# Attention phase: the transposes of each query tile's weighted sums, spread over two steps of the tensor engine's schedule

A Trainium2 kernel in raw Bass, reviewed for correctness before it was run.

## The reference

~~~python
import numpy as np
import jax
import jax.numpy as jnp
def _softmax(x, axis=-1):
    return jax.nn.softmax(x, axis=axis)
def _gelu(x):
    return jax.nn.gelu(x, approximate=True)
def _silu(x):
    return jax.nn.silu(x)
def _sigmoid(x):
    return jax.nn.sigmoid(x)
def _layernorm(x, axis=-1, eps=1e-05):
    m = jnp.mean(x, axis=axis, keepdims=True)
    v = jnp.var(x, axis=axis, keepdims=True)
    return (x - m) / jnp.sqrt(v + eps)
def _scatter_add(tgt, idx, src, axis=0):
    return tgt.at[idx].add(src)
def _segment_sum(src, seg, n):
    return jax.ops.segment_sum(src, seg, n)
kernel_name = 'mk_seq_postln_d1_jaxref_r4_775450'
def setup_inputs(seed: int=0):
    np.random.seed(seed)
    _w = jnp.asarray
    def _L0_attn_setup():
        import math
        import jax, jax.numpy as jnp
        import numpy as np
        H = 16
        LAYER_POS = 12
        LAM_INIT = 0.8 - 0.6 * math.exp(-0.3 * (LAYER_POS - 1))
        LN_EPS = 1e-05
        def _heads(t, B, S, h, d):
            return t.reshape(B, S, h, d).transpose(0, 2, 1, 3)
        key = jax.random.key(seed)
        ks = jax.random.split(key, 12)
        B, S, E = (2, 512, 256)
        d = E // H
        w = 0.02
        return {'x': jax.random.normal(ks[0], (B, S, E), jnp.float32), 'Wq1': jax.random.normal(ks[1], (E, E), jnp.float32) * w, 'Wq2': jax.random.normal(ks[2], (E, E), jnp.float32) * w, 'Wk1': jax.random.normal(ks[3], (E, E), jnp.float32) * w, 'Wk2': jax.random.normal(ks[4], (E, E), jnp.float32) * w, 'Wv': jax.random.normal(ks[5], (E, 2 * E), jnp.float32) * w, 'Wo': jax.random.normal(ks[6], (2 * E, E), jnp.float32) * w, 'lq1': jax.random.normal(ks[7], (H, d), jnp.float32) * 0.1, 'lk1': jax.random.normal(ks[8], (H, d), jnp.float32) * 0.1, 'lq2': jax.random.normal(ks[9], (H, d), jnp.float32) * 0.1, 'lk2': jax.random.normal(ks[10], (H, d), jnp.float32) * 0.1}
    _L0_attn_in = _L0_attn_setup()
    def _L0_ffn_setup():
        import jax, jax.numpy as jnp
        import numpy as np
        D_IN, D_HID = (256, 1024)
        def _ternary(key, shape):
            return jax.random.randint(key, shape, -1, 2).astype(jnp.float32)
        def _tlin(x, w, s):
            return jnp.einsum('bsi,oi->bso', x, w) * s
        key = jax.random.key(seed)
        ks = jax.random.split(key, 12)
        inv = lambda fan: 1.0 / np.sqrt(fan).astype(np.float32)
        return {'x': jax.random.normal(ks[0], (4, 512, D_IN), dtype=jnp.float32), 'w1_w': _ternary(ks[1], (D_HID, D_IN)), 'w1_s': jax.random.uniform(ks[2], (D_HID,), dtype=jnp.float32) * inv(D_IN), 'w2_w': _ternary(ks[3], (D_HID, D_IN)), 'w2_s': jax.random.uniform(ks[4], (D_HID,), dtype=jnp.float32) * inv(D_IN), 'h1_w': _ternary(ks[5], (D_HID, D_HID)), 'h1_s': jax.random.uniform(ks[6], (D_HID,), dtype=jnp.float32) * inv(D_HID), 'h2_w': _ternary(ks[7], (D_HID, D_HID)), 'h2_s': jax.random.uniform(ks[8], (D_HID,), dtype=jnp.float32) * inv(D_HID), 'w3_w': _ternary(ks[9], (D_IN, D_HID)), 'w3_s': jax.random.uniform(ks[10], (D_IN,), dtype=jnp.float32) * inv(D_HID)}
    _L0_ffn_in = _L0_ffn_setup()
    _d = {'L0_attn_x': _L0_attn_in['x'], 'L0_attn_Wq1': _L0_attn_in['Wq1'], 'L0_attn_Wq2': _L0_attn_in['Wq2'], 'L0_attn_Wk1': _L0_attn_in['Wk1'], 'L0_attn_Wk2': _L0_attn_in['Wk2'], 'L0_attn_Wv': _L0_attn_in['Wv'], 'L0_attn_Wo': _L0_attn_in['Wo'], 'L0_attn_lq1': _L0_attn_in['lq1'], 'L0_attn_lk1': _L0_attn_in['lk1'], 'L0_attn_lq2': _L0_attn_in['lq2'], 'L0_attn_lk2': _L0_attn_in['lk2'], 'L0_ffn_w1_w': _L0_ffn_in['w1_w'], 'L0_ffn_w1_s': _L0_ffn_in['w1_s'], 'L0_ffn_w2_w': _L0_ffn_in['w2_w'], 'L0_ffn_w2_s': _L0_ffn_in['w2_s'], 'L0_ffn_h1_w': _L0_ffn_in['h1_w'], 'L0_ffn_h1_s': _L0_ffn_in['h1_s'], 'L0_ffn_h2_w': _L0_ffn_in['h2_w'], 'L0_ffn_h2_s': _L0_ffn_in['h2_s'], 'L0_ffn_w3_w': _L0_ffn_in['w3_w'], 'L0_ffn_w3_s': _L0_ffn_in['w3_s']}
    _x0 = _d['L0_attn_x']
    _d['L0_attn_x'] = jax.random.normal(jax.random.fold_in(jax.random.key(seed), 1), (2, 2048, 256), dtype=_x0.dtype)
    del _x0
    return _d
def reference(L0_attn_x, L0_attn_Wq1, L0_attn_Wq2, L0_attn_Wk1, L0_attn_Wk2, L0_attn_Wv, L0_attn_Wo, L0_attn_lq1, L0_attn_lk1, L0_attn_lq2, L0_attn_lk2, L0_ffn_w1_w, L0_ffn_w1_s, L0_ffn_w2_w, L0_ffn_w2_s, L0_ffn_h1_w, L0_ffn_h1_s, L0_ffn_h2_w, L0_ffn_h2_s, L0_ffn_w3_w, L0_ffn_w3_s):
    def _L0_attn_ref(x, Wq1, Wq2, Wk1, Wk2, Wv, Wo, lq1, lk1, lq2, lk2):
        import math
        import jax, jax.numpy as jnp
        import numpy as np
        H = 16
        LAYER_POS = 12
        LAM_INIT = 0.8 - 0.6 * math.exp(-0.3 * (LAYER_POS - 1))
        LN_EPS = 1e-05
        def _heads(t, B, S, h, d):
            return t.reshape(B, S, h, d).transpose(0, 2, 1, 3)
        B, S, E = x.shape
        d = E // H
        scale = 1.0 / math.sqrt(d)
        q1 = _heads(x @ Wq1, B, S, H, d)
        q2 = _heads(x @ Wq2, B, S, H, d)
        k1 = _heads(x @ Wk1, B, S, H, d)
        k2 = _heads(x @ Wk2, B, S, H, d)
        v = _heads(x @ Wv, B, S, H, 2 * d)
        causal = jnp.tril(jnp.ones((S, S), dtype=bool))
        neg_inf = jnp.float32(-jnp.inf)
        s1 = jnp.einsum('bhqd,bhkd->bhqk', q1, k1) * scale
        s2 = jnp.einsum('bhqd,bhkd->bhqk', q2, k2) * scale
        a1 = jax.nn.softmax(jnp.where(causal, s1, neg_inf), axis=-1)
        a2 = jax.nn.softmax(jnp.where(causal, s2, neg_inf), axis=-1)
        lam = jnp.exp(jnp.sum(lq1 * lk1, axis=-1)) - jnp.exp(jnp.sum(lq2 * lk2, axis=-1)) + LAM_INIT
        comb = a1 - lam[None, :, None, None] * a2
        out = jnp.einsum('bhqk,bhkv->bhqv', comb, v)
        mu = jnp.mean(out, axis=-1, keepdims=True)
        var = jnp.mean(jnp.square(out - mu), axis=-1, keepdims=True)
        normed = (out - mu) * jax.lax.rsqrt(var + LN_EPS)
        scaled = normed * (1.0 - LAM_INIT)
        merged = scaled.transpose(0, 2, 1, 3).reshape(B, S, 2 * E)
        return merged @ Wo
    def _L0_ffn_ref(x, w1_w, w1_s, w2_w, w2_s, h1_w, h1_s, h2_w, h2_s, w3_w, w3_s):
        import jax, jax.numpy as jnp
        import numpy as np
        D_IN, D_HID = (256, 1024)
        def _ternary(key, shape):
            return jax.random.randint(key, shape, -1, 2).astype(jnp.float32)
        def _tlin(x, w, s):
            return jnp.einsum('bsi,oi->bso', x, w) * s
        h = jax.nn.silu(_tlin(x, w1_w, w1_s)) * _tlin(x, w2_w, w2_s)
        h = jax.nn.gelu(_tlin(h, h1_w, h1_s), approximate=False)
        h = jax.nn.gelu(_tlin(h, h2_w, h2_s), approximate=False)
        return _tlin(h, w3_w, w3_s)
    x = L0_attn_x
    x = _layernorm(x + _L0_attn_ref(x, L0_attn_Wq1, L0_attn_Wq2, L0_attn_Wk1, L0_attn_Wk2, L0_attn_Wv, L0_attn_Wo, L0_attn_lq1, L0_attn_lk1, L0_attn_lq2, L0_attn_lk2), axis=-1)
    x = _layernorm(x + _L0_ffn_ref(x, L0_ffn_w1_w, L0_ffn_w1_s, L0_ffn_w2_w, L0_ffn_w2_s, L0_ffn_h1_w, L0_ffn_h1_s, L0_ffn_h2_w, L0_ffn_h2_s, L0_ffn_w3_w, L0_ffn_w3_s), axis=-1)
    return x
_drawn_inputs = setup_inputs
def setup_inputs(seed=0):
    import zlib
    import numpy as np
    out = dict(_drawn_inputs(seed))
    spreads = {}
    factors = {'L0_attn_lq1': 7.062,
     'L0_attn_lk1': 6.921,
     'L0_attn_lq2': 7.347,
     'L0_attn_lk2': 7.514,
     'L0_ffn_w1_w': 8.0,
     'L0_ffn_w1_s': 8.0,
     'L0_ffn_w2_w': 8.0,
     'L0_ffn_w2_s': 8.0,
     'L0_ffn_h1_w': 8.0,
     'L0_ffn_h1_s': 8.0,
     'L0_ffn_h2_w': 8.0,
     'L0_ffn_h2_s': 8.0,
     'L0_ffn_w3_w': 8.0,
     'L0_ffn_w3_s': 8.0}
    for name, (base, spread) in spreads.items():
        noise = np.random.default_rng([zlib.crc32(name.encode()), seed]).standard_normal(out[name].shape)
        drawn = base * np.exp(spread * noise) if base else spread * noise
        out[name] = jnp.asarray(drawn.astype(out[name].dtype))
    for name, factor in factors.items():
        out[name] = (out[name] * factor).astype(out[name].dtype)
    return out
~~~

## The kernel before

This version passed the check below.

Parts that the change does not touch are left out, as marked.

~~~python
import math
from contextlib import ExitStack
import concourse.bass as bass
from concourse import mybir
F32 = mybir.dt.float32
F32R = mybir.dt.float32r
BF16 = mybir.dt.bfloat16
I32 = mybir.dt.int32
ACT = mybir.ActivationFunctionType
ALU = mybir.AluOpType
AXIS = mybir.AxisListType
BATCH, SEQ, EMBED = 2, 2048, 256
HEADS, HEAD_DIM = 16, 16
VALUE_DIM = 2 * HEAD_DIM
HIDDEN = 1024
TOKENS = BATCH * SEQ
PARTS = 128
TILE = 512
SUBS = TILE // PARTS
TILES = TOKENS // TILE
BLOCKS = TOKENS // PARTS
EC = EMBED // PARTS
HC = HIDDEN // PARTS
VC = HEADS * VALUE_DIM // PARTS
KEY_BLOCKS = SEQ // PARTS
QUERY_TILES = SEQ // TILE
SCALE = 1.0 / math.sqrt(HEAD_DIM)
LAM_INIT = 0.8 - 0.6 * math.exp(-0.3 * (12 - 1))
LN_EPS = 1e-5
LOWEST = -3.0e38
PARTS_KEPT = 2
SCORE_ROWS = 3 * HEAD_DIM
SHIFT_ROWS = 2
STACK_ROWS = SCORE_ROWS + SHIFT_ROWS
HALF_ROWS = 64
ONES_ROW = 32
KINDS = ("q1", "q2", "k1", "k2")
CHUNK = HIDDEN
FFN_CHUNKS = {"w1t": (0, 2), "w2t": (2, 4), "h1t": (4, 12), "h2t": (12, 20), "w3t": (20, 22)}
CHUNKS = 22
EARLY_CHUNKS = 7
LAYERS = 2 * HC
SAFE_BOUND = 30.0
BOUND_MARGIN = 1.02
# ... lines 45 to 48 left out
def layer_kernel(nc, x, xt, wqk, wv, wo, lq1, lk1, lq2, lk2, ffn, scales, s3, out):
    qk_raw = nc.dram_tensor("qk_raw", (2, EMBED, 2, TOKENS), F32, kind="Internal").ap()
    values = nc.dram_tensor("values", (HEADS, PARTS, BLOCKS, VALUE_DIM), F32, kind="Internal").ap()
    shift = nc.dram_tensor("shift", (SHIFT_ROWS, HEADS, 2, TOKENS), F32, kind="Internal").ap()
    ones = nc.dram_tensor("ones", (HALF_ROWS - SCORE_ROWS, TOKENS), F32, kind="Internal").ap()
    diffs = nc.dram_tensor("diffs", (BLOCKS, PARTS, HEADS, VALUE_DIM), F32, kind="Internal").ap()
    with ExitStack() as ctx:
        def sb(name, shape, dt=F32):
            return ctx.enter_context(nc.sbuf_tensor(name, shape, dt))
# ... lines 58 to 71 left out
        with ExitStack() as weights:
            whole = weights.enter_context(nc.sbuf_tensor("ffn_r", [PARTS, CHUNKS, CHUNK], F32R))
# ... lines 74 to 85 left out
class Room:
# ... lines 87 to 92 left out
    def sb(self, name, shape, dt=F32):
        return self.ctx.enter_context(self.nc.sbuf_tensor(f"{self.phase}_{name}", shape, dt))
    def twins(self, name, shape):
        with self.nc.sbuf_tensor(f"{self.phase}_{name}_raw", shape, F32) as raw:
            pass
        return raw, self.sb(name, shape, F32R)
    def ps(self, name, shape):
        return self.ctx.enter_context(self.nc.psum_tensor(f"{self.phase}_{name}", shape, F32))
    def sem(self, name):
        return self.ctx.enter_context(self.nc.semaphore(f"{self.phase}_{name}"))
# ... lines 103 to 107 left out
def project_phase(nc, keep, rounded, heads, xt_in, wqk_in, wv_in, lam_in, ffn, ffn_s, qk_raw, values, shift, ones, later_credits):
    scales, s3 = ffn_s
    M_TILES = len(KINDS) * EC
    BANKS = 4
    COPIES = 6
    STAGES = 2
    PASSES = [(0, 0), (1, 0), (0, 1)]
    LAST = TILES - 1
    q0, k0, v0, spare = heads["q_raw"][0], heads["k_raw"][0], heads["v"][0], heads["spare"]
    with Room(nc, "proj") as room:
# ... lines 118 to 182 left out
        CHUNK_AT = 1
        X_AT = 4
        CUT_AT = {3: "q", 4: "k"}
# ... lines 186 to 259 left out
        def _(act):
# ... lines 261 to 272 left out
            for t in range(TILES):
                for m in range(M_TILES):
# ... lines 275 to 280 left out
                    s = value_tile(t, m)
                    if s is not None:
                        if s == 0:
                            act.wait_ge(ones_done, 2)
# ... lines 285 to 298 left out
        def _(dve):
# ... lines 300 to 316 left out
            def mark_rows():
                dve.wait_ge(ident_done, 2)
                by_half = ident[:, :].rearrange("p (s r) -> p s r", s=2)
                for which, places in enumerate((QUERY_PLACES, KEY_PLACES)):
                    nc.vector.tensor_reduce(row_sums[:, which, :], by_half[:, :, place_rows(0, places.index(1))], AXIS.X, ALU.add).then_inc(row_vec, 1)
                nc.vector.tensor_tensor(keep["shift_row"][:, :], by_half[:, 0, SCORE_ROWS:SCORE_ROWS + 1], by_half[:, 1, SCORE_ROWS:SCORE_ROWS + 1], ALU.add).then_inc(row_vec, 1)
                dve.wait_ge(row_vec, 2)
# ... lines 324 to 334 left out
            for t in range(TILES):
                for m in range(M_TILES):
# ... lines 337 to 351 left out
                    if m in CUT_AT and t > 0:
                        name = CUT_AT[m]
                        first = 0 if name == "q" else 2 * EC
                        for kind in range(2):
                            made = M_TILES * (t - 1) + first + kind * EC
                            dve.wait_ge(copy_stored[made % COPIES], copy_free(made + COPIES))
                        i = 2 * (t - 1) + (name == "k")
# ... lines 359 to 375 left out
        def _(pe):
            for t in range(TILES):
                pe.wait_ge(xt_ready, t + 1)
                for m in range(M_TILES):
# ... lines 380 to 385 left out
                    for c in range(EC):
                        for i, (a, b) in enumerate(PASSES):
                            last = nc.tensor.matmul(qk_ps[n % BANKS][:, :], wqk[a][:, kind, c, o * PARTS:(o + 1) * PARTS], xt[t % 2][b][:, c, :],
                                                    start=(c == 0 and i == 0), stop=(c == EC - 1 and i == len(PASSES) - 1))
                    last.then_inc(qk_projected, 1)
                    s = value_tile(t, m)
                    if s is not None:
                        if t == 0:
                            pe.wait_ge(wv_ready, 1)
                        else:
                            pe.wait_ge(v_copied, SUBS * (t - 1) + s + 1)
                        for c in range(EC):
                            for i, (a, b) in enumerate(PASSES):
                                last = nc.tensor.matmul(v_ps[s][:, :, :], xt[t % 2][b][:, c, s * PARTS:(s + 1) * PARTS], wv[a][:, c * HEADS:(c + 1) * HEADS, :],
                                                        start=(c == 0 and i == 0), stop=(c == EC - 1 and i == len(PASSES) - 1))
                        last.then_inc(v_projected, 1)
def cut_piece(nc, dve, raw, stack, high, low_rows, made_high, i, made):
    nc.vector.tensor_copy(high, raw).then_inc(made_high, 1)
# ... lines 404 to 406 left out
QUERY_PLACES = (0, 0, 1)
KEY_PLACES = (0, 1, 0)
PIECE = TILE
PIECES = TOKENS // PIECE
STACK_DMAS = 2 * 4
# ... lines 412 to 439 left out
MAX_CHUNKS = [(qb, s, c) for qb in range(KEY_BLOCKS) for s in range(2) for c in range(qb // SUBS + 1)]
MAX_BANKS = 4
MAX_CUTS = 3
MAX_STORES = 2 * 16
# ... lines 444 to 448 left out
def maximum_phase(nc, keep, sems, heads, qk_raw, shift, ones):
    CHUNKS = MAX_CHUNKS
    NCH = len(CHUNKS)
    BANKS = MAX_BANKS
    CUTS = MAX_CUTS
    STORES = MAX_STORES
    HALVINGS = 4 * PIECES
# ... lines 456 to 459 left out
    with Room(nc, "max") as room:
        future = room.sb("future", [PARTS, PARTS], BF16)
        ident_b = room.sb("ident_b", [PARTS, PARTS], BF16)
        chunk_max = room.sb("chunk_max", [PARTS, 2, KEY_BLOCKS, QUERY_TILES])
        row_max = room.sb("row_max", [PARTS, 2 * KEY_BLOCKS])
        neg = room.sb("neg", [2 * KEY_BLOCKS, PARTS])
# ... lines 466 to 498 left out
        def _(pe):
            exact = pe.value_load(keep["exact"][0:1, 0:1])
            with pe.If(exact != 0):
                pe.wait_ge(const_done, 4)
                with pe.Fori(0, HEADS) as h:
                    pe.wait_ge(halved, HALVINGS * h + HALVINGS)
                    for b in range(BATCH):
                        n = h * BATCH + b
                        for m, (qb, s, c) in enumerate(CHUNKS):
# ... lines 508 to 511 left out
                            rows = slice(s * HALF_ROWS, s * HALF_ROWS + SCORE_ROWS)
                            last = nc.tensor.matmul(bank[:, 0:cols], q_sb[rows, b * SEQ + qb * PARTS:b * SEQ + (qb + 1) * PARTS],
                                                    k_sb[rows, b * SEQ + c * TILE:b * SEQ + c * TILE + cols], start=True, stop=not on_diagonal)
                            if on_diagonal:
                                last = nc.tensor.matmul(bank[:, cols - PARTS:cols], ident_b[:, :], future[:, :], start=False, stop=True)
                            last.then_inc(scored, 1)
                        pe.wait_ge(row_ready, n + 1)
                        pe.wait_ge(cut, CUTS * n + CUTS)
# ... lines 520 to 553 left out
PROBS = 4
def attention_sems(room):
    sems = {name: room.sem(f"attn_{name}") for name in
            ("scored", "exp_done", "mask_begun", "masked", "probs_free", "sums_copied", "turned", "sums_bank_free", "vec", "diff_ready", "stored",
             "shift_ready", "shift_added", "cut_high", "cut_done", "w_loaded", "w_rounded", "compared", "wide_ready", "wide_reduced")}
    sems["values_loaded"] = [room.sem(f"attn_values_loaded{u}") for u in range(2)]
    sems["stacks_loaded"] = [[room.sem(f"attn_stacks_loaded{u}{b}") for b in range(BATCH)] for u in range(2)]
    credits = [(sems["probs_free"], PROBS), (sems["sums_bank_free"], 2), (sems["turned"], 1), (sems["stored"], 16 * BATCH)]
    return sems, credits
def attention_phase(nc, keep, sems, heads, qk_raw, shift, ones, values, ffn, rounded, diffs):
    STEPS = [(0, j) for j in (0, 2, 3, 1)]
    for t in range(1, QUERY_TILES):
        third = SUBS * t // 3
        order = list(range(SUBS * t)) + [SUBS * t, SUBS * t + 3]
        order.insert(2 * third + SUBS * t % 3 // 2, SUBS * t + 1)
        order.insert(third, SUBS * t + 2)
        STEPS += [(t, j) for j in order]
    END = [max(k for k, (t, _) in enumerate(STEPS) if t == tile) for tile in range(QUERY_TILES)]
    UNITS = []
    for k, (t, j) in enumerate(STEPS):
        UNITS += [(k, [0, 1])] if j - SUBS * t >= SUBS // 2 else [(k, [0]), (k, [1])]
    NU = len(UNITS)
    LAST_UNIT = [max(n for n, (step, _) in enumerate(UNITS) if step == k) for k in range(len(STEPS))]
    LAG = 3
    TURN_LAG = 2
    MASKS = [sum(j >= SUBS * t for t, j in STEPS[:k + 1]) for k in range(len(STEPS))]
    NS = len(STEPS)
    NT = QUERY_TILES
    SLOTS = 3
    D = VALUE_DIM
    VEC = 5
    LAST = HEADS - 1
    def window(t, j):
        return max(0, j - SUBS * t) * PARTS
    with Room(nc, "attn") as room:
        q_sb, k_sb, v_sb, spare = (heads[name] for name in ("q", "k", "v", "spare"))
        q_raw, k_raw = heads["q_raw"], heads["k_raw"]
        stage = spare[:, 1, :].bitcast(F32)
        probs = [room.sb(f"probs{n}", [PARTS, BATCH, 2, TILE]) for n in range(PROBS)]
        sums_sb = room.sb("sums_sb", [PARTS, TILE])
        raw = room.sb("raw", [PARTS, SUBS * BATCH, 2, D])
        recip = room.sb("recip", [PARTS, SUBS * BATCH, 2])
        total = room.sb("total", [PARTS, SUBS * BATCH])
        diff = room.sb("diff", [PARTS, KEY_BLOCKS * BATCH, D])
        s_ps = [room.ps(f"s_ps{n}", [PARTS, 2, TILE]) for n in range(SLOTS)]
        sums_ps = [room.ps(f"sums_ps{n}", [PARTS, TILE]) for n in range(2)]
        (scored, exp_done, mask_begun, masked, probs_free, sums_copied, turned, sums_bank_free, vec, diff_ready, stored,
         shift_ready, shift_added, cut_high, cut_done, w_loaded, w_rounded, compared, wide_ready, wide_reduced, stacks_loaded, values_loaded) = (sems[name] for name in (
             "scored", "exp_done", "mask_begun", "masked", "probs_free", "sums_copied", "turned", "sums_bank_free", "vec", "diff_ready", "stored",
             "shift_ready", "shift_added", "cut_high", "cut_done", "w_loaded", "w_rounded", "compared", "wide_ready", "wide_reduced",
             "stacks_loaded", "values_loaded"))
        STORES = 16 * BATCH
        TAIL = 2
        CUT_ORDER = [(name, piece) for piece in range(PIECES) for name in ("k", "q")]
        CUTS = len(CUT_ORDER)
        EARLY_CUTS = CUTS // BATCH
        HALVES = 2 * (CHUNKS - EARLY_CHUNKS)
        def half_chunk(n):
            k, half = divmod(n, 2)
            return EARLY_CHUNKS + k, bass.ts(half, PIECE)
        block = room.block()
        def all_heads(head):
            for h in range(HEADS):
                head(h, h % 2, h // 2, h == 0, h == LAST)
        @block.sync
        def _(sp):
            def head(h, u, r, first, last):
                if not last:
                    sp.wait_ge(probs_free, PROBS + NS * h)
                    load_shift(sp.dma_start, q_raw[1 - u], shift, stacks_loaded[1 - u][0], h + 1, slice(0, TOKENS))
                    for b in range(BATCH):
                        load_stacks(sp.dma_start, q_raw[1 - u], k_raw[1 - u], qk_raw, ones, stacks_loaded[1 - u][b], h + 1, STACK_ROWS, slice(b * SEQ, (b + 1) * SEQ))
                    sp.dma_start(v_sb[1 - u][:, :, :], values[h + 1]).then_inc(values_loaded[1 - u], 16)
                for n in (2 * h, 2 * h + 1):
                    if n < HALVES:
                        if n > 0:
                            sp.wait_ge(compared, n)
                        k, cols = half_chunk(n)
                        sp.dma_start(stage, ffn[k, :, cols]).then_inc(w_loaded, 16)
                sp.wait_ge(diff_ready, NT * h + NT)
                for b in range(BATCH):
                    sp.dma_start(diffs[b * KEY_BLOCKS:(b + 1) * KEY_BLOCKS, :, h, :].rearrange("k p n -> p k n"),
                                 diff[:, :, :].rearrange("p (k b) n -> p k b n", b=BATCH)[:, :, b, :]).then_inc(stored, 16)
            all_heads(head)
            sp.wait_ge(stored, STORES + STORES * HEADS)
        @block.gpsimd
        def _(pool):
            for h in range(HEADS):
                for k, (t, j) in enumerate(STEPS):
                    if j < SUBS * t:
                        continue
                    off = window(t, j)
                    pool.wait_ge(exp_done, NU * h + LAST_UNIT[k] + 1)
                    pool.sem_inc(mask_begun, 1)
                    corner = probs[k % PROBS][:, :, :, off:off + PARTS].rearrange("p b s n -> p (b s) n")
                    pool.affine_select(out=corner, in_=corner, compare_op=ALU.is_ge, fill=0.0, base=0,
                                       pattern=[[0, 2 * BATCH], [1, PARTS]], channel_multiplier=-1).then_inc(masked, 1)
                    if h == LAST and k == END[1]:
                        pool.wait_ge(wide_ready, 1)
                        pool.partition_all_reduce(keep["wide_col"][:, 1:2], keep["wide_col"][:, 0:1], PARTS, bass.bass_isa.ReduceOp.max).then_inc(wide_reduced, 1)
        @block.scalar
        def _(act):
            for h in range(HEADS):
                for n, (k, batches) in enumerate(UNITS):
                    t, j = STEPS[k]
                    off = window(t, j)
                    width = TILE - off
                    if batches[0] == 0:
                        act.wait_ge(probs_free, NS * h + k + 1)
                    act.wait_ge(scored, NU * h + n + 1)
                    weights = probs[k % PROBS][:, batches[0]:batches[-1] + 1, :, off:TILE].rearrange("p b s n -> p s b n")
                    side_by_side = s_ps[n % SLOTS][:, :, 0:len(batches) * width].rearrange("p s (b n) -> p s b n", n=width)
                    nc.scalar.activation(weights, side_by_side, ACT.Exp, scale=SCALE).then_inc(exp_done, 1)
        @block.tensor
        def _(pe):
            def scores(h, u, r, first, n):
                k, batches = UNITS[n]
                t, j = STEPS[k]
                off = window(t, j)
                width = TILE - off
                if first and STEPS[k][1] == 0 and batches[0] == 0:
                    pe.wait_ge(shift_added, 2 * (t + 1))
                    if t == QUERY_TILES - 1:
                        pe.wait_ge(cut_done, TAIL)
                if n == 0 and not first:
                    pe.wait_ge(values_loaded[u], 16 * ((h + 1) // 2))
                    pe.wait_ge(cut_done, TAIL + CUTS * h)
                if not first or n >= SLOTS:
                    pe.wait_ge(exp_done, NU * h + n - SLOTS + 1)
                for place, b in enumerate(batches):
                    for s in range(2):
                        rows = slice(s * HALF_ROWS, s * HALF_ROWS + STACK_ROWS)
                        last = nc.tensor.matmul(s_ps[n % SLOTS][:, s, place * width:(place + 1) * width],
                                                k_sb[u][rows, b * SEQ + j * PARTS:b * SEQ + (j + 1) * PARTS],
                                                q_sb[u][rows, b * SEQ + t * TILE + off:b * SEQ + (t + 1) * TILE], start=True, stop=True)
                last.then_inc(scored, 1)
            def weigh(h, u, k):
                t, j = STEPS[k]
                off = window(t, j)
                sums = sums_ps[t % 2]
                pe.wait_ge(exp_done, NU * h + LAST_UNIT[k] + 1)
                if j >= SUBS * t:
                    pe.wait_ge(masked, SUBS * NT * h + MASKS[k])
                if j == 0:
                    pe.wait_ge(sums_bank_free, NT * h + t + 1)
                for b in range(BATCH):
                    for s in range(2):
                        c = 2 * b + s
                        last = nc.tensor.matmul(sums[c * D:(c + 1) * D, off:TILE], v_sb[u][:, b * KEY_BLOCKS + j, :], probs[k % PROBS][:, b, s, off:TILE],
                                                start=(j == 0), stop=(k == END[t]))
                last.then_inc(probs_free, 1)
            def turn(h, t):
                pe.wait_ge(sums_copied, NT * h + t + 1)
                for i in range(SUBS):
                    last = nc.tensor.transpose(sums_ps[t % 2][:, i * PARTS:(i + 1) * PARTS], sums_sb[:, i * PARTS:(i + 1) * PARTS], keep["ident"][:, :])
                last.then_inc(turned, 1)
            def use(h, u, first, k):
                if k < 0:
                    if first:
                        return
                    h, u, k = h - 1, 1 - u, k + NS
                weigh(h, u, k)
                if k - TURN_LAG in END:
                    turn(h, END.index(k - TURN_LAG))
                elif k - TURN_LAG + NS in END and not first:
                    turn(h - 1, END.index(k - TURN_LAG + NS))
            def head(h, u, r, first, last):
                for k in range(NS):
                    for n, (step, _) in enumerate(UNITS):
                        if step == k:
                            scores(h, u, r, first, n)
                    use(h, u, first, k - LAG)
                if last:
                    for k in range(NS - LAG, NS):
                        use(h, u, first, k)
                    turn(h, QUERY_TILES - 1)
            all_heads(head)
        @block.vector
        def _(dve):
            def add_shift(t):
                for s in range(2):
                    rows = slice(s * HALF_ROWS + ONES_ROW, (s + 1) * HALF_ROWS)
                    both = q_sb[0][rows, :].rearrange("p (b n) -> p b n", b=BATCH)[:, :, bass.ts(t, TILE)]
                    nc.vector.tensor_scalar(both, both.bitcast(F32), keep["shift_add"][rows, 0:1], None, ALU.add).then_inc(shift_added, 1)
            def finish_query_rows():
                nc.vector.scalar_tensor_tensor(keep["query_rows"][:, :], keep["safe_row"][:, :], -1.0, keep["shift_add"][:, :], ALU.mult, ALU.add).then_inc(shift_ready, 1)
                dve.wait_ge(shift_ready, 1)
                nc.vector.tensor_tensor(keep["query_rows"][:, :], keep["query_rows"][:, :], keep["low_rows"][:, 0:1], ALU.add).then_inc(shift_ready, 1)
                dve.wait_ge(shift_ready, 2)
            def cut_stacks(h, u, b):
                dmas = STACK_DMAS + (2 if b == 0 else 0)
                dve.wait_ge(stacks_loaded[u][b], 16 * dmas * ((h + 1) // 2))
                for i in range(b * EARLY_CUTS, (b + 1) * EARLY_CUTS):
                    name, piece = CUT_ORDER[i]
                    low_rows = keep["query_rows"][:, 0:1] if name == "q" else keep["low_rows"][:, 1:2]
                    cut_piece(nc, dve, heads[f"{name}_raw"][u][:, bass.ts(piece, PIECE)], heads[name][u][:, bass.ts(piece, PIECE)], spare[:, 0, :], low_rows, cut_high, TAIL + CUTS * (h - 1) + i, cut_done)
            def round_half(n):
                k, cols = half_chunk(n)
                dve.wait_ge(w_loaded, 16 * n + 16)
                nc.vector.tensor_copy(rounded[:, k, cols], stage).then_inc(w_rounded, 1)
                dve.wait_ge(w_rounded, n + 1)
                nc.vector.scalar_tensor_tensor(stage, rounded[:, k, cols].bitcast(F32), 1.0, stage, ALU.mult, ALU.not_equal,
                                               accum_out=keep["counts"][:, EARLY_CHUNKS + n:EARLY_CHUNKS + n + 1]).then_inc(compared, 1)
            def sum_counts():
                dve.wait_ge(compared, HALVES)
                nc.vector.tensor_reduce(keep["wide_col"][:, 0:1], keep["counts"][:, 0:EARLY_CHUNKS + HALVES], AXIS.X, ALU.add).then_inc(wide_ready, 1)
            def set_wide():
                dve.wait_ge(wide_reduced, 1)
                nc.vector.tensor_scalar(keep["wide"][:, :], keep["wide_col"][:, 1:2], 0.0, None, ALU.is_gt)
            def tile(h, t):
                n = NT * h + t
                bank = sums_ps[t % 2]
                dve.wait_ge(probs_free, PROBS + NS * h + END[t] + 1)
                dve.wait_ge(turned, n + 1)
                nc.vector.tensor_copy(sums_sb[:, :], bank[:, :]).then_inc(sums_copied, 1)
                dve.wait_ge(turned, n + 2)
                nc.vector.tensor_copy(raw[:, :, :, :].rearrange("p k s d -> p (k s d)"), bank[:, :]).then_inc(sums_bank_free, 1)
                v0 = VEC * n
                rows = diff[:, SUBS * BATCH * t:SUBS * BATCH * (t + 1), :]
                sums = raw[:, :, :, :].rearrange("p k s d -> p (k s) d")
                dve.wait_ge(sums_bank_free, 2 + n + 1)
                nc.vector.reciprocal(recip[:, :, :], raw[:, :, :, D - 1]).then_inc(vec, 1)
                dve.wait_ge(vec, v0 + 1)
                nc.vector.tensor_tensor(sums[:, :, 0:D - 1], sums[:, :, 0:D - 1],
                                        recip[:, :, :].rearrange("p k s -> p (k s)").unsqueeze(2).to_broadcast([PARTS, 2 * SUBS * BATCH, D - 1]), ALU.mult).then_inc(vec, 1)
                dve.wait_ge(vec, v0 + 2)
                dve.wait_ge(stored, STORES * h + STORES)
                nc.vector.scalar_tensor_tensor(rows[:, :, 0:D - 1], raw[:, :, 1, 0:D - 1], keep["neg_lam"][:, bass.ts(h, 1)], raw[:, :, 0, 0:D - 1], ALU.mult, ALU.add).then_inc(vec, 1)
                dve.wait_ge(vec, v0 + 3)
                nc.vector.tensor_reduce(total[:, :], rows[:, :, 0:D - 1], AXIS.X, ALU.add).then_inc(vec, 1)
                dve.wait_ge(vec, v0 + 4)
                nc.vector.tensor_scalar(rows[:, :, D - 1], total[:, :], -1.0, None, ALU.mult).then_inc(vec, 1)
                dve.wait_ge(vec, v0 + 5)
                dve.sem_inc(diff_ready, 1)
            add_shift(0)
            for i, name in enumerate(("q", "k")):
                cut_piece(nc, dve, heads[f"{name}_raw"][0][:, bass.ts(TILES - 1, TILE)], heads[name][0][:, bass.ts(TILES - 1, TILE)], spare[:, 0, :],
                          keep["low_rows"][:, i:i + 1], cut_high, i, cut_done)
            for t in range(1, QUERY_TILES):
                add_shift(t)
            finish_query_rows()
            for h in range(HEADS):
                tile(h, 0)
                tile(h, 1)
                if h < LAST:
                    cut_stacks(h + 1, 1 - h % 2, 0)
                else:
                    sum_counts()
                tile(h, 2)
                if h < LAST:
                    cut_stacks(h + 1, 1 - h % 2, 1)
                else:
                    set_wide()
                if 2 * h < HALVES:
                    round_half(2 * h)
                tile(h, 3)
                if 2 * h + 1 < HALVES:
                    round_half(2 * h + 1)
def load_weights_phase(nc, keep, ffn, whole):
    with Room(nc, "wide") as room:
        loaded = room.sem("loaded")
        block = room.block()
        @block.sync
        def _(sp):
            wide = sp.value_load(keep["wide"][0:1, 0:1])
            with sp.If(wide != 0):
                for k in range(CHUNKS):
                    sp.dma_start(whole[:, k, :], ffn[k]).then_inc(loaded, 16)
                sp.wait_ge(loaded, 16 * CHUNKS)
def finish_sems(room):
    wo_loaded = room.sem("wo_loaded")
    heads_loaded = room.sem("heads_loaded")
    x_loaded = [room.sem(f"x_loaded{u}") for u in range(2)]
    squared = room.sem("squared")
    summed = room.sem("summed")
    head_vec = room.sem("head_vec")
    head_var_ready = room.sem("head_var_ready")
    head_root_ready = room.sem("head_root_ready")
    normed_ready = room.sem("normed_ready")
    normed_turned = room.sem("normed_turned")
    normed_copied = room.sem("normed_copied")
    normed_low = room.sem("normed_low")
    wo_high = room.sem("wo_high")
    wo_low = room.sem("wo_low")
    projected = room.sem("projected")
    mid_added = room.sem("mid_added")
    y_added = room.sem("y_added")
    norm_sems = {which: dict(
        vec=room.sem(f"{which}_vec"), aggr_begun=room.sem(f"{which}_aggr_begun"), var_ready=room.sem(f"{which}_var_ready"),
        root_ready=room.sem(f"{which}_root_ready"), ready=room.sem(f"{which}_ready"),
    ) for which in ("mid", "y")}
    mid_turned = room.sem("mid_turned")
    xt_high = room.sem("xt_high")
    xt_ready = room.sem("xt_ready")
    up_projected = room.sem("up_projected")
    gate_ready = room.sem("gate_ready")
    gated = room.sem("gated")
    gated_high = room.sem("gated_high")
    gated_low = room.sem("gated_low")
    hid_projected = room.sem("hid_projected")
    gelu_done = room.sem("gelu_done")
    hid_high = room.sem("hid_high")
    hid_low = room.sem("hid_low")
    y_projected = room.sem("y_projected")
    y_free = room.sem("y_free")
    stored = room.sem("stored")
    credits = [(summed, 2), (xt_ready, EC), (gelu_done, LAYERS), (hid_low, LAYERS), (y_free, 2 * SUBS), (stored, 16)]
    return (wo_loaded, heads_loaded, x_loaded, squared, summed, head_vec, head_var_ready, head_root_ready, normed_ready, normed_turned,
            normed_copied, normed_low, wo_high, wo_low, projected, mid_added, y_added, norm_sems, mid_turned, xt_high, xt_ready, up_projected, gate_ready, gated,
            gated_high, gated_low, hid_projected, gelu_done, hid_high, hid_low, y_projected, y_free, stored), credits
def finish_phase(nc, keep, sems, phase, split, weights, x, wo, diffs, out):
    x_v = x.rearrange("b (t s p) e -> (b t) p s e", s=SUBS, p=PARTS)
    out_v = out.rearrange("b (t s p) e -> (b t) p s e", s=SUBS, p=PARTS)
    d_v = diffs.rearrange("(t s) p h d -> t p s (h d)", s=SUBS)
    D = VALUE_DIM
    HALF = SUBS // 2
    CUTS = 2 if split else 1
    part_type = F32R if split else F32
    PASSES = [(0, 0), (1, 0), (0, 1)] if split else [(0, 0)]
    with Room(nc, phase) as room:
# ... lines 874 to 903 left out
        LAST = TILES - 1
# ... lines 905 to 954 left out
        def _(pe):
            ident = keep["ident"]
            def turn_heads(n, s):
# ... lines 958 to 962 left out
                for c in range(VC):
                    last = nc.tensor.transpose(turn_ps[s % 2][:, c * PARTS:(c + 1) * PARTS], heads_sb[:, s, c * PARTS:(c + 1) * PARTS], ident[:, :])
                last.then_inc(normed_turned, 1)
            def project(n, s):
                pe.wait_ge(normed_cut, SUBS * n + s + 1)
                if s == 0:
                    pe.wait_ge(y_free, SUBS * n + SUBS)
                for c in range(VC):
                    for k, (a, b) in enumerate(PASSES):
                        last = nc.tensor.matmul(y_ps[s // HALF][:, s % HALF, :], normed_t[a][:, c * PARTS:(c + 1) * PARTS], wo_p[b][:, c, :],
                                                start=(c == 0 and k == 0), stop=(c == VC - 1 and k == len(PASSES) - 1))
                last.then_inc(projected, 1)
            def turn_mid(n, u):
                pe.wait_ge(norm_sems["mid"]["ready"], SUBS * n + SUBS)
                for c in range(EC):
                    for s in range(SUBS):
                        last = nc.tensor.transpose(turn_ps[c][:, s * PARTS:(s + 1) * PARTS], mid[u][:, s, c * PARTS:(c + 1) * PARTS], ident[:, :])
                    last.then_inc(mid_turned, 1)
            def begin():
                if split:
# ... lines 983 to 991 left out
            BETWEEN = {(0, 5): [(turn_heads, 0)], (0, 6): [(turn_heads, 1)], (0, 7): [(project, 0), (turn_heads, 2)],
                       (1, 0): [(project, 1), (turn_heads, 3)], (1, 1): [(project, 2)], (1, 2): [(project, 3)]}
            def tile(t, u, r, prior, more):
                pe.wait_ge(xt_ready, EC * t + 2 * EC)
                for m in range(HC):
# ... lines 997 to 1001 left out
                    for w, bank in zip(("w1t", "w2t"), pair):
                        for c in range(EC):
                            for k in range(CUTS):
                                last = nc.tensor.matmul(bank[:, :], weights[w][:, c, m * PARTS:(m + 1) * PARTS], xt[k][:, c, :],
                                                        start=(c == 0 and k == 0), stop=(c == EC - 1 and k == CUTS - 1))
                    last.then_inc(up_projected, 1)
                for layer, (w, hid, ready, first) in enumerate([("h1t", hid_a, gated_ready, HC * t), ("h2t", hid_b, hid_ready, LAYERS * t + LAYERS)]):
                    for m in range(HC):
                        n = layer * HC + m
# ... lines 1011 to 1014 left out
                        for c in range(HC):
                            if m == 0:
                                pe.wait_ge(ready, first + c + 1)
                            for k in range(CUTS):
                                last = nc.tensor.matmul(hid_ps[m % 4][:, :], weights[w][:, c, m * PARTS:(m + 1) * PARTS], hid[k][:, c, :],
                                                        start=(c == 0 and k == 0), stop=(c == HC - 1 and k == CUTS - 1))
                        last.then_inc(hid_projected, 1)
                        if more:
                            for step, s in BETWEEN.get((layer, m), []):
# ... lines 1024 to 1026 left out
                for s, chunks in [(0, range(HC - 1)), (1, range(HC - 1)), (0, [HC - 1]), (1, [HC - 1]), (2, range(HC)), (3, range(HC))]:
                    if 0 in chunks:
                        pe.wait_ge(y_free, SUBS * t + 2 * SUBS + max(0, s - 1))
                    for c in chunks:
                        if s == 0:
                            pe.wait_ge(hid_ready, LAYERS * t + LAYERS + HC + c + 1)
                        for k in range(CUTS):
                            last = nc.tensor.matmul(y_ps[s % 2][:, s // 2, :], hid_a[k][:, c, s * PARTS:(s + 1) * PARTS], weights["w3t"][:, c, :],
                                                    start=(c == 0 and k == 0), stop=(c == HC - 1 and k == CUTS - 1))
                    if HC - 1 in chunks:
                        last.then_inc(y_projected, 1)
            all_tiles(pe, begin, tile, lambda: None)
        @block.scalar
        def _(act):
# ... lines 1041 to 1068 left out
            BETWEEN = {(0, 6): 0, (0, 7): 1, (1, 0): 2, (1, 1): 3}
# ... lines 1070 to 1108 left out
        def _(dve):
            LOW_AT = {(0, 6): 0, (0, 7): 1, (1, 0): 2, (1, 1): 3}
# ... lines 1111 to 1244 left out
SMALL = ["L0_attn_lq1", "L0_attn_lk1", "L0_attn_lq2", "L0_attn_lk2"]
SCALES = ["L0_ffn_w1_s", "L0_ffn_w2_s", "L0_ffn_h1_s", "L0_ffn_h2_s"]
def kernel(**inputs):
# ... lines 1248 to 1252 left out
    def chunks(name):
        turned = rows_first(np.asarray(inputs[f"L0_ffn_{name}_w"]).T).reshape(PARTS, -1, CHUNK)
        return turned.transpose(1, 0, 2)
    x = np.asarray(inputs["L0_attn_x"])
    laid = {
# ... lines 1258 to 1269 left out
    for name, a in laid.items():
        a = np.ascontiguousarray(a)
        arrays[f"in_{name}"] = a
        args.append(nc.dram_tensor(f"in_{name}", a.shape, mybir.dt.from_np(a.dtype), kind="ExternalInput").ap())
    out = nc.dram_tensor("out", (BATCH, SEQ, EMBED), F32, kind="ExternalOutput").ap()
# ... lines 1275 to 1278 left out
~~~

## The change

After a query tile's weighted sums are accumulated and copied out, four transposes turn them back into the same PSUM bank. The change issues them as two pairs, one after the weigh step `TURN_LAG` past the tile's end and one a step later, so that a shorter burst stands between consecutive score and weigh matmuls. The first pair takes the wait on `sums_copied`, and the second pair's last transpose raises `turned`. The vector engine's side keeps its counts.

~~~diff
--- before.py
+++ after.py
@@ -701,23 +701,27 @@
                         c = 2 * b + s
                         last = nc.tensor.matmul(sums[c * D:(c + 1) * D, off:TILE], v_sb[u][:, b * KEY_BLOCKS + j, :], probs[k % PROBS][:, b, s, off:TILE],
                                                 start=(j == 0), stop=(k == END[t]))
                 last.then_inc(probs_free, 1)
-            def turn(h, t):
-                pe.wait_ge(sums_copied, NT * h + t + 1)
-                for i in range(SUBS):
+            def turn(h, t, part):
+                if part == 0:
+                    pe.wait_ge(sums_copied, NT * h + t + 1)
+                for i in range(part * SUBS // 2, (part + 1) * SUBS // 2):
                     last = nc.tensor.transpose(sums_ps[t % 2][:, i * PARTS:(i + 1) * PARTS], sums_sb[:, i * PARTS:(i + 1) * PARTS], keep["ident"][:, :])
-                last.then_inc(turned, 1)
+                if part == 1:
+                    last.then_inc(turned, 1)
             def use(h, u, first, k):
                 if k < 0:
                     if first:
                         return
                     h, u, k = h - 1, 1 - u, k + NS
                 weigh(h, u, k)
-                if k - TURN_LAG in END:
-                    turn(h, END.index(k - TURN_LAG))
-                elif k - TURN_LAG + NS in END and not first:
-                    turn(h - 1, END.index(k - TURN_LAG + NS))
+                for part in range(2):
+                    done = k - TURN_LAG - part
+                    if done in END:
+                        turn(h, END.index(done), part)
+                    elif done + NS in END and not first:
+                        turn(h - 1, END.index(done + NS), part)
             def head(h, u, r, first, last):
                 for k in range(NS):
                     for n, (step, _) in enumerate(UNITS):
                         if step == k:
@@ -725,9 +729,10 @@
                     use(h, u, first, k - LAG)
                 if last:
                     for k in range(NS - LAG, NS):
                         use(h, u, first, k)
-                    turn(h, QUERY_TILES - 1)
+                    for part in range(2):
+                        turn(h, QUERY_TILES - 1, part)
             all_heads(head)
         @block.vector
         def _(dve):
             def add_shift(t):
~~~

## The check

The check is the build for the chip, then a run in the instruction-level simulator with its race detector on. The run must end, and the outputs must be finite and agree with the reference within bounds. The ways it can end:

A. it passes
B. a data race: two accesses to the same memory (SBUF, PSUM or DRAM) that nothing orders, a PSUM bank conflict among them
C. a semaphore race: a wait that different increments can meet, or an increment or clear that is not ordered with a wait and can change what the wait sees
D. deadlock or hang: instructions wait on each other for ever, whether the build finds the cycle, the simulator stops, or the run times out
E. NaN or inf turns up in an output or on the way
F. wrong values: finite, but they differ from the reference by more than the check allows
G. a read of memory that was never written or still holds another tile's data, or an access out of bounds
H. the build refuses the kernel: no space, an operand or instruction that the hardware rules do not allow, or a check of the builder such as low-precision accumulation
I. the chip stops the program with an error

## The review, before the run

**Schedule.** `STEPS` has 4, 8, 12 and 16 steps, so `NS` = 40 and `END` = [3, 11, 23, 39]. The old code turned a tile after weigh 5, 13, 25 and step 1 of the next head. Now part 0 runs there, and part 1 (with `turned`) runs after weigh 6, 14, 26 and step 2 of the next head.

**Indices, safe.** `range(part * SUBS // 2, (part + 1) * SUBS // 2)` gives 0–1 and 2–3, so all four blocks are covered. For tile 3, `done + NS` is 39 at k=1 (part 0) and at k=2 (part 1), both with `h - 1`. The remapped k = 37..39 match nothing. The last head issues both parts explicitly. Each tile therefore gets one `turned` increment.

**sums_sb, safe.** Part 1 follows part 0 on one engine, so the single `sums_copied` wait covers both. The next overwrite waits for `turned >= n+1`, which the later part raises. The Trainium skill's TensorE page says matmuls complete in program order, so one increment on the last transpose covers the first pair too.

**PSUM banks, safe.** Weigh matmuls between the parts write the other `sums_ps` bank. Re-use waits on `sums_bank_free`: weigh 12 needs tile 0, turned by 6; weigh 24 needs tile 1, turned by 14; weigh 4 of the next head needs tile 3, turned by its step 2. These waits leave room. The vector engine reads a bank only after `turned >= n+2`.

**SP, safe.** The loads for head h+1 are issued before SP waits on `diff_ready`, so step 2 of the next head does not depend on that wait. The `cut_done` wait is met before `tile(h, 3)`.

**Least trusted: Pool in the last head.** Pool's stream also holds `if h == LAST and k == END[1]`, where it does `pool.wait_ge(wide_ready, 1)` after masking step 11. No later mask can be made until `wide_ready` arrives. That comes from `sum_counts()`, which the vector engine runs only after `tile(15, 1)`.

`tile(15, 1)` has n = 61 and executes `dve.wait_ge(turned, n + 2)`, that is 63. With one credit, this needs the 62nd increment, from `turn(15, 1, 1)`. That call now comes after `weigh(15, u, 14)`.

Query tile 2 starts at k=12. `third` is 2. The inserts place 9 at index 5 and then 10 at index 2, so the order is [0, 1, 10, 2, 3, 4, 9, 5, 6, 7, 8, 11]. Step 14 is j = 10, which is at least `SUBS * t` = 8, so it is diagonal. `weigh` therefore executes `pe.wait_ge(masked, SUBS * NT * h + MASKS[k])`, with `MASKS[14]` = 4 + 4 + 1 = 9, a target of 249.

Pool has made 240 + 8 = 248 masks when it stops at `wide_ready`. The cycle is:

- PE waits in weigh 14 for mask 249 from Pool.
- Pool waits for `wide_ready` from the vector engine.
- The vector engine waits in `tile(15, 1)` for `turned` = 63.
- `turned` = 63 comes from PE, behind weigh 14.

Nothing else raises these semaphores. The credits listed cover `probs_free`, `sums_bank_free`, `turned` and `stored` only. The old code raised `turned` after weigh 13, which is j = 1 and needs no mask, so it escaped by exactly one step. Earlier heads have no `wide_ready` wait and run through. The scalar engine then stalls on `probs_free`, and the whole phase stops.

**Numerics.** The arithmetic and the accumulation flags are unchanged.

A 2%, B 1%, C 1%, D 94%, E 0%, F 1%, G 0%, H 1%, I 0%.

Forecast: D

## The result

The version deadlocked.

~~~text
DeadlockException: Deadlock detected!
simulate(): machine quiescent with 44 timeline(s) still parked — deadlock:
  core 0 I-14911: parked on DeviceAcquire { device: Engine { engine: PE, component: WAIT_STAGE }, role: OTHER, parts: DeviceParts { mask: 65535, mode: 0 } }
  core 0 I-14911: parked on SemWait { wait: SyncWait { sync_type: semaphore, id: 157, ant_name: Some("finish_attn_masked"), wait_mode: sem_ge_imm, wait_value: Some(249), wait_reg: None }, receive_overhead_ns: 29 }
  core 0 I-14912: parked on DeviceAcquire { device: Engine { engine: PE, component: WAIT_STAGE }, role: OTHER, parts: DeviceParts { mask: 65535, mode: 0 } }
  core 0 I-14913: parked on DeviceAcquire { device: Engine { engine: PE, component: WAIT_STAGE }, role: OTHER, parts: DeviceParts { mask: 65535, mode: 0 } }
  core 0 I-14914: parked on DeviceAcquire { device: Engine { engine: PE, component: WAIT_STAGE }, role: OTHER, parts: DeviceParts { mask: 65535, mode: 0 } }
  core 0 I-14915: parked on DeviceAcquire { device: Engine { engine: PE, component: WAIT_STAGE }, role: OTHER, parts: DeviceParts { mask: 65535, mode: 0 } }
  core 0 I-14916: parked on DeviceAcquire { device: Engine { engine: PE, component: WAIT_STAGE }, role: OTHER, parts: DeviceParts { mask: 65535, mode: 0 } }
  core 0 I-14918: parked on DeviceAcquire { device: Engine { engine: PE, component: WAIT_STAGE }, role: OTHER, parts: DeviceParts { mask: 65535, mode: 0 } }
  core 0 I-14919: parked on DeviceAcquire { device: Engine { engine: PE, component: WAIT_STAGE }, role: OTHER, parts: DeviceParts { mask: 65535, mode: 0 } }
  core 0 I-14925: parked on DeviceAcquire { device: Engine { engine: PE, component: ISSUE_QUEUE }, role: OTHER, parts: DeviceParts { mask: 65535, mode: 0 } }
  core 0 I-17423: parked on SemWait { wait: SyncWait { sync_type: semaphore, id: 160, ant_name: Some("finish_attn_turned"), wait_mode: sem_ge_imm, wait_value: Some(63), wait_reg: None }, receive_overhead_ns: 7 }
  core 0 I-17425: parked on DeviceAcquire { device: Engine { engine: DVE, component: WAIT_STAGE }, role: OTHER, parts: DeviceParts { mask: 65535, mode: 0 } }
  core 0 I-17427: parked on DeviceAcquire { device: Engine { engine: DVE, component: WAIT_STAGE }, role: OTHER, parts: DeviceParts { mask: 65535, mode: 0 } }
  core 0 I-17429: parked on DeviceAcquire { device: Engine { engine: DVE, component: WAIT_STAGE }, role
~~~

## The repair

A later version passed the same check. Against the failing version:

~~~diff
--- before.py
+++ after.py
@@ -792,24 +792,24 @@
                 dve.sem_inc(diff_ready, 1)
             add_shift(0)
             for i, name in enumerate(("q", "k")):
                 cut_piece(nc, dve, heads[f"{name}_raw"][0][:, bass.ts(TILES - 1, TILE)], heads[name][0][:, bass.ts(TILES - 1, TILE)], spare[:, 0, :],
                           keep["low_rows"][:, i:i + 1], cut_high, i, cut_done)
             for t in range(1, QUERY_TILES):
                 add_shift(t)
             finish_query_rows()
             for h in range(HEADS):
+                if h == LAST:
+                    sum_counts()
                 tile(h, 0)
                 tile(h, 1)
                 if h < LAST:
                     cut_stacks(h + 1, 1 - h % 2, 0)
-                else:
-                    sum_counts()
                 tile(h, 2)
                 if h < LAST:
                     cut_stacks(h + 1, 1 - h % 2, 1)
                 else:
                     set_wide()
                 if 2 * h < HALVES:
                     round_half(2 * h)
                 tile(h, 3)
                 if 2 * h + 1 < HALVES:
~~~

## Which parts matter

Each of these was run through the same check:

- only the part of the repair at lines 801 to 801 (from `tile(h, 0)`) of the failing version: passed the check
- only the part of the repair at lines 805 to 806 (from `else:`) of the failing version: deadlocked, as before

## Why

**The lines.** The split moves the `turned` increment one weigh step later:

- `done = k - TURN_LAG - part`
- `if part == 1:` followed by `last.then_inc(turned, 1)`

The vector and Pool streams did not change, and in the last head they depend on where that increment falls.

**The counts.** `END` is [3, 11, 23, 39]. Query tile 1 ends at step 11, so part 0 follows `weigh` 13 and part 1, with the increment, follows `weigh` 14. Tile 2 starts at step 12, and its order begins [0, 1, 10, ...]. Step 14 is therefore j = 10, which is diagonal because it is at least 8. Its `weigh` executes `pe.wait_ge(masked, SUBS * NT * h + MASKS[k])` with 16 · 15 + 9 = 249.

**Code order in head 15.**

- PE: `weigh` 13, `turn(15, 1, 0)`, `weigh` 14 (waits for mask 249), `turn(15, 1, 1)` (raises `turned`).
- Vector engine: `tile(h, 0)`, `tile(h, 1)`, then `sum_counts()`, which raises `wide_ready`. In `tile(15, 1)` n is 61, so `dve.wait_ge(turned, n + 2)` asks for 63.
- Pool: masks step 11, which is the 248th mask, executes `pool.wait_ge(wide_ready, 1)`, and only then masks step 14.

With its one credit, `turned` reaches 63 at the 62nd turn, which is `turn(15, 1, 1)`. PE waits for Pool's mask 249, Pool waits for the vector engine's `wide_ready`, and the vector engine waits for PE's 63rd count. None of them can move.

**The message.** It shows two of the three edges: PE parked on `finish_attn_masked` at 249, and a wait on `finish_attn_turned` at 63, with vector engine instructions queued at its wait stage. The value 249 fits only head 15, ninth mask. The value 63 could also be the first `turned` wait of `tile(15, 2)`, but `tile(15, 1)` asks for it earlier and stops there. The printed text breaks off before any Pool line, so the third edge rests on the code and on the repair runs.

Before the change, all four transposes and the increment followed `weigh` 13. That step is j = 1 and needs no mask, so `sum_counts()` could run without PE getting past `weigh` 14. The margin was one step.

**The repair.** The inserted `if h == LAST:` / `sum_counts()` before `tile(h, 0)` is the cure. Run alone, it passed. `sum_counts()` waits for `compared` to reach `HALVES` = 30. The last `round_half` calls, numbers 28 and 29, are in head 14 of the same stream, so that wait is for earlier work of its own stream. `wide_ready` then depends on PE only up to `turn(14, 3, 1)`, which the vector engine's `tile(14, 3)` needs; it follows `weigh` 2 of head 15, and the masks needed up to there come before Pool's `wide_ready` wait. This takes an edge out of the cycle and does not merely quiet the check. The split turn stays as it was.

Removing the `else:` call cures nothing. Run alone it deadlocked, and the code says why: no `sum_counts()` is left, so nothing raises `wide_ready`. In the full repair it drops a second reduction into `keep["wide_col"][:, 0:1]` with a second `wide_ready` increment, a repetition the insertion-only run passed with.

**Not settled.** The log of the removal-only run is not printed, so whether the same instructions were parked there is unknown. Whether the split turn makes the kernel faster is also not shown.

## On a chip

Yes, a chip would hang too: each engine has its own instruction stream and the three semaphore waits can never be met, so the run would end at the runtime's execution timeout. This rests on the waits in the code and on the Trainium skill's page on debugging hangs, which names an unsatisfiable set of semaphore waits as a cause. No chip run is shown.

## The review in hindsight

The review named the fault and its letter. The deciding step was reading Pool's stream past the masks to `pool.wait_ge(wide_ready, 1)`, which the change does not touch, and asking which vector instruction raises `wide_ready` and what stands before it.

It then worked out the step order instead of assuming that step 14 was an ordinary key block. That gave j = 10, a diagonal step, and the target of 249. It also gave 63 for `turned`. Both values appear in the tool's message.

Comparing with the old position, after `weigh` 13 at j = 1, explained why the earlier version passed. The repair runs support the third edge, which the printed message does not show. One sentence of the review is too broad: the vector engine also reads a bank before `turned >= n+2`, in the copy to `sums_sb`, which waits for `probs_free` and `turned >= n+1`. The forecast does not rest on it.

## What to carry to other kernels

When an increment moves later in one engine's stream, list every wait that the stream now passes before it, and follow each one back through the other engines to see whether any of them needs that increment. Do this for the special trips as well: here 15 heads have no such cycle, and only the last, with its extra `wide_ready` wait in Pool's stream, closes one. Look for signals whose instruction stands later in its stream than its own inputs require; moving `sum_counts()` ahead of the tiles was enough to pass.
